# A change to a kernel

A Trainium2 kernel in raw Bass. Each change is traced through the code before it is run; then its result is given, and at the end why.

## The inputs

From the reference program:

~~~python
kernel_name = 'mk_xattn_ffn_d2_seqx_r4_b799e8'
~~~

The reference program's inputs, by name, type and shape:

~~~text
x: float32 [8, 256, 256]
ctx_1024: float32 [8, 256, 256]
mask_BxSxS2_bk1: bool [8, 256, 256]
L0_xattn_Wq: float32 [256, 256]
L0_xattn_bq: float32 [256]
L0_xattn_Wk: float32 [256, 256]
L0_xattn_bk: float32 [256]
L0_xattn_Wv: float32 [256, 256]
L0_xattn_bv: float32 [256]
L0_xattn_Wo: float32 [256, 256]
L0_xattn_bo: float32 [256]
L0_ffn_w_gate: float32 [704, 256]
L0_ffn_w_up: float32 [704, 256]
L0_ffn_w_down: float32 [256, 704]
L1_xattn_W_Q: float32 [256, 1024]
L1_xattn_W_K: float32 [256, 1024]
L1_xattn_W_V: float32 [256, 1024]
L1_xattn_W_O: float32 [1024, 256]
L1_ffn_w1: float32 [256, 1024]
L1_ffn_b1: float32 [1024]
L1_ffn_w2: float32 [1024, 256]
L1_ffn_b2: float32 [256]
~~~

## The kernel

This version passes the check below. Parts that the changes do not touch are left out, as marked.

~~~python
from contextlib import ExitStack
import concourse.bass as bass
from concourse import mybir
F32 = mybir.dt.float32
U8 = mybir.dt.uint8
I32 = mybir.dt.int32
ALU = mybir.AluOpType
ACT = mybir.ActivationFunctionType
AX_X = mybir.AxisListType.X
P = 128
BATCH, SEQ, DM = 8, 256, 256
GROUP = 512
TILES = GROUP // P
GROUPS = BATCH * SEQ // GROUP
KC = DM // P
# ... lines 16 to 19 left out
PAIRS = HEADS * DK1 // P
# ... lines 21 to 23 left out
FC1 = FF1 // P
BLOCK = 16
LN_EPS = 1e-5
CLIP = 1e-12
MASKED = -1.0e30
FIX = 1.5 * 2.0 ** 15
STEP = 0.25
KNOT_BITS, LINE_BITS = -64, 63
LINE_BASE = 2.0 ** 17
LINE_BASE_BITS = (127 + 17) << 23
# ... lines 34 to 43 left out
GELUS = 4
KEYS_AHEAD = 1
AHEAD, BEHIND = 1, 1
# ... lines 47 to 49 left out
HALVES = 2
VALUES = [(t, n) for t in range(TILES) for n in range(2)]
VALUES_FIRST, VALUES_INNER, VALUES_LATE = VALUES[0:3], VALUES[3:4], VALUES[4:8]
QUANTS = HALVES + TILES
UP_ROWS = 2 * FF0 // P
ROWS_A_PIECE = 3
# ... lines 56 to 61 stand in the diff
    def __init__(self):
        self.turns = [0] * 8
        self.place = {}
    def add(self, key, bank):
        self.place[key] = (bank, self.turns[bank])
        self.turns[bank] += 1
class Pass:
    def __init__(self, jobs, ahead):
        self.jobs, self.ahead = jobs, ahead
# ... lines 71 to 74 left out
    jobs = Jobs()
# ... lines 76 to 106 left out
def jobs_last_hidden(jobs):
    for h in range(HALVES):
        jobs.add(("xT3", h), 2 + h)
    for m in range(FC1):
        jobs.add(("f", m), m % 4)
def jobs_last_out(jobs):
    for h in range(HALVES):
        jobs.add(("o2", h), 6 + h)
def jobs_middle(with_weights):
    jobs = Jobs()
    for key, place in zip(VALUES_FIRST, (2, 3, 6)):
        jobs.add(("v1",) + key, place)
    jobs.add(("xT1", 0), 4)
    for key in VALUES_INNER:
# ... lines 121 to 139 left out
    for key, place in zip(VALUES_LATE[1:], (1, 2, 3)):
        jobs.add(("v1",) + key, place)
    for h in range(HALVES):
# ... lines 143 to 148 left out
    for p in range(PAIRS):
        jobs.add(("pv1", p), 6)
    for t in range(TILES):
        jobs.add(("o1", t), 4 + t)
# ... lines 153 to 161 stand in the diff
    return 8 * (quad // 2) + 2 * j + quad % 2
def round_units0(r):
    return range(4 * r, 4 * r + 4)
def unit1(i):
# ... lines 166 to 168 left out
def xattn_ffn_twice(nc, x, ctxT, mask, wq0, bq0, wk0, bk0, wv0, bv0, wo0, wgate, wup, wdown,
                    wq1, wk1, wv1, wo1, w1, b1, w2, b2, ident, spread, out):
    up_jobs = [[(0, r, c) for c in range(KC) for r in range(n, min(n + 2, UP_ROWS))] for n in range(0, UP_ROWS, 2)]
    down_jobs = [[(1, r, c) for c in (n, n + 1) for r in range(KC)] for n in range(0, FC0, 2)]
# ... lines 173 to 179 left out
    middles, crossings = [], []
# ... lines 181 to 184 left out
    closing_pass = next_pass(jobs_last_layer())
    with ExitStack() as ctx:
        def sb(name, shape, dt=F32):
            return ctx.enter_context(nc.sbuf_tensor(name, shape, dt))
# ... lines 189 to 191 left out
        wq0_s, wk0_s = sb("wq0_s", [P, KC, HEADS * DK0]), sb("wk0_s", [P, KC, HEADS * DK0])
        wv0_s, wo0_s = sb("wv0_s", [P, KC, DM]), sb("wo0_s", [P, HEAD_CHUNKS, DM])
        wgu_s = sb("wgu_s", [P, KC, 2, FF0])
        wd_s = sb("wd_s", [P, FC0, DM])
        wq1_s, wk1_s, wv1_s = (sb(n, [P, KC, HEADS * DK1]) for n in ("wq1_s", "wk1_s", "wv1_s"))
        wo1_s = sb("wo1_s", [P, PAIRS, DM])
        w1_s, w2_s = sb("w1_s", [P, KC, FF1]), sb("w2_s", [P, FC1, DM])
        bq0_s, bk0_s, b1_s = sb("bq0_s", [P, KEY_CHUNKS]), sb("bk0_s", [P, KEY_CHUNKS]), sb("b1_s", [P, FC1])
        even_parts, even_rows = sb("even_parts", [P, P // PAD0]), sb("even_rows", [P, 1])
# ... lines 201 to 206 stand in the diff
        x_s, ctxT_s = sb("x_s", [P, TILES, DM]), sb("ctxT_s", [P, KC, GROUP])
        mask_s, maskbias = sb("mask_s", [P, 4, SEQ // 4], I32), sb("maskbias", [P, 4, SEQ])
        res_a = sb("res_a", [P, TILES, DM])
        act_s = sb("act_s", [P, 3, TILES * DM])
        res_b, xn = (act_s[:, n, :].rearrange("p (t d) -> p t d", t=TILES) for n in range(2))
        xnT = act_s[:, 2, :].rearrange("p (c q) -> p c q", c=KC)
        stats, moments = sb("stats", [P, TILES, 6]), sb("moments", [P, TILES, 2])
        var_eps, rstd = sb("var_eps", [P, TILES]), sb("rstd", [P, TILES])
        v0 = sb("v0", [P, TILES, HEADS // 2, 3, DK0])
        big_q, big_k, big_v, big_c = (sb(n, [P, 8, GROUP]) for n in ("big_q", "big_k", "big_v", "big_c"))
        ring = sb("ring", [P, PRING + TRING, 2 * SEQ])
        row_max, row_sum, row_inv = (sb(n, [P, UNITS, 2]) for n in ("row_max", "row_sum", "row_inv"))
        block_max, scale, inv_scale = (sb(n, [P, PIECE // BLOCK]) for n in ("block_max", "scale", "inv_scale"))
        xn0, ffn_out = res_a, xn
        k0, q0 = big_k[:, 0:KEY_CHUNKS, :], big_k[:, KEY_CHUNKS:KEY_CHUNKS + QUADS, :]
        c0, over_sum = big_c[:, 0:HEAD_CHUNKS, :], big_c[:, HEAD_CHUNKS, 0:SEQ]
        q1, k1, c1 = big_k, big_v, big_c
        v1 = big_q[:, :, :].rearrange("p (t n) c -> p t (n c)", t=TILES)
        hT = big_c[:, 0:FC0, :]
# ... lines 226 to 231 stand in the diff
        probs1 = probs + [act_s[:, 2, n * 2 * SEQ:(n + 1) * 2 * SEQ].rearrange("p (a k) -> p a k", a=2) for n in range(PRING1 - PRING)]
        probsT = [ring[:, PRING + n, :].rearrange("p (a q) -> p a q", a=2) for n in range(TRING)]
        flat_ring = ring[:, :, :].rearrange("p n c -> p (n c)")
        fp4_temps = flat_ring[:, 0:1024], flat_ring[:, 1024:2048]
        hid = [flat_ring[:, 2048 + n * FC0 * P:2048 + (n + 1) * FC0 * P] for n in range(2)]
        xn_halves = [act_s[:, 1, n * 2 * DM:(n + 1) * 2 * DM] for n in range(HALVES)]
        up_raw = act_s[:, :, :].rearrange("p a b -> p (a b)")[:, 0:UP_ROWS * DM].rearrange("p (r k) -> p r k", k=DM)
        down_raw = big_c[:, 5:8, :].rearrange("p a b -> p (a b)").rearrange("p (r k) -> p r k", r=KC)
        flat_up = up_raw.rearrange("p r k -> p (r k)")
        weight_pieces = [flat_up[:, n:min(n + PIECE, UP_ROWS * DM)] for n in range(0, UP_ROWS * DM, PIECE)]
        weight_pieces += [down_raw[:, r, 0:FF0] for r in range(KC)]
        wgu_flat = wgu_s[:].rearrange("p c w f -> p c (w f)")
        flat_q = big_q[:, :, :].rearrange("p a b -> p (a b)")
        piece_temps = [flat_q[:, FC0 * DM + n * PIECE:FC0 * DM + (n + 1) * PIECE] for n in range(2)]
# ... lines 246 to 249 left out
        x_loaded, ctx_loaded, mask_loaded = sem("x_loaded"), sem("ctx_loaded"), sem("mask_loaded")
        stored, out_free = sem("stored"), sem("out_free")
        consts_set, fp4_cleared, down_cleared = sem("consts_set"), sem("fp4_cleared"), sem("down_cleared")
# ... lines 253 to 257 left out
        ln_stats, ln_moments, ln_var, ln_rstd, xn_ready = (sem(n) for n in ("ln_stats", "ln_moments", "ln_var", "ln_rstd", "xn_ready"))
# ... lines 259 to 262 left out
        g_fixed, g_knot, g_line, g_low, g_high, y_ready = (sem(n) for n in ("g_fixed", "g_knot", "g_line", "g_low", "g_high", "y_ready"))
        o_bias, o_round, out_ready = sem("o_bias"), sem("o_round"), sem("out_ready")
        def is_filled(at, key):
            return filled[at.jobs.place[key][0]], at.count(key, 1)
        def is_drained(at, key):
            return drained[at.jobs.place[key][0]], at.count(key, 1)
        def psum(at, key):
            return bank[at.jobs.place[key][0]]
        def fill(at, key):
            return filled[at.jobs.place[key][0]]
        def drain(at, key):
            return drained[at.jobs.place[key][0]]
# ... lines 275 to 290 left out
        def _(sp):
# ... lines 292 to 307 left out
            split, end = FF0 // P * P, FF0 // P
# ... lines 309 to 322 left out
            for g in range(GROUPS - 1):
# ... lines 324 to 327 left out
                sp.wait_ge(*is_filled(middles[g], ("v1",) + VALUES_LATE[-1]))
                load_ctx(g + 1)
                store_group(g)
            store_group(GROUPS - 1)
        @block.gpsimd
        def _(pool):
# ... lines 334 to 336 left out
            pool.memset(minus_half[:], -0.5).then_inc(consts_set, 1)
            pool.memset(gelu_bias[:, 0:1], -FIX).then_inc(consts_set, 1)
            pool.memset(gelu_bias[:, 1:2], STEP - FIX).then_inc(consts_set, 1)
            pool.memset(v0[:], 0.0).then_inc(consts_set, 1)
            pool.memset(ones_by_head[:, 1, :], 0.0).then_inc(consts_set, 1)
# ... lines 342 to 348 stand in the diff
                    pool.wait_ge(ln_var, n * HALVES + h + 1)
                    pool.tensor_tensor(rstd[:, half], var_eps[:, half], minus_half[:, half], ALU.pow).then_inc(ln_rstd, 1)
            def mask_to_bias():
                pool.tensor_scalar(maskbias[:], mask_s[:].bitcast(U8), MASKED, None, ALU.mult).then_inc(bias_ready, 1)
            def normalize_heads(g):
                for i in range(UNITS):
                    pool.wait_ge(inv1, g * UNITS + i + 1)
                    for a in range(2):
                        ins = pool.tensor_tensor(probs1[i % PRING1][:, a, :], probs1[i % PRING1][:, a, :],
                                                 row_inv[:, i, a:a + 1].to_broadcast([P, SEQ]), ALU.mult)
                    ins.then_inc(norm1, 1)
            def bias_x(g):
                pool.wait_ge(xn_ready, (0 if g == 0 else 4 * g - 1) * TILES + TILES)
                pool.tensor_tensor(x_s[:], x_s[:], bo0_s[:].unsqueeze(1).to_broadcast([P, TILES, DM]), ALU.add).then_inc(x_biased, 1)
# ... lines 363 to 378 left out
            last = GROUPS - 1
# ... lines 380 to 384 left out
        def _(act):
# ... lines 386 to 396 left out
            def evacuate_weights(at, n):
# ... lines 398 to 407 left out
                act.activation(dst, src, ACT.Copy).then_inc(drain(at, key), 1)
            def evacuate_xT(at, s, h, dst):
                key = (f"xT{s}", h)
                act.wait_ge(*is_filled(at, key))
                act.activation(dst[:, :, 2 * P * h:2 * P * (h + 1)], psum(at, key)[:].rearrange("p (c q) -> p c q", c=KC),
                               ACT.Copy).then_inc(drain(at, key), 1)
            def evacuate_probsT(at, s, u):
                key = (f"t{s}", u)
                act.wait_ge(*is_filled(at, key))
                act.activation(probsT[u % TRING][:, :, :].rearrange("p a q -> p (a q)"), psum(at, key)[:], ACT.Copy).then_inc(drain(at, key), 1)
            def hidden(at, m, buf):
                act.wait_ge(*is_filled(at, ("f", m)))
                act.activation(buf[:, 0, :], psum(at, ("f", m))[:], ACT.Identity, bias=b1_s[:, m:m + 1]).then_inc(drain(at, ("f", m)), 1)
            def hidden_fixed(at, g, m, buf):
                act.wait_ge(*is_drained(at, ("f", m)))
                act.activation(buf[:, 0, :], buf[:, 0, :], ACT.Identity, bias=gelu_bias[:, 2:3]).then_inc(g_fixed, 1)
            def gelu_low(g, m, buf):
                act.wait_ge(g_knot, g * (2 * FC1) + 2 * m + 1)
                act.activation(buf[:, 3, :], buf[:, 2, :], ACT.Gelu, bias=gelu_bias[:, 0:1]).then_inc(g_low, 1)
# ... lines 427 to 432 stand in the diff
                    m = 2 * c + n
                    ins = act.activation(q0[:, m, :], psum(at, ("q0", c))[:], ACT.Identity, bias=query_bias[:, m:m + 1],
                                         scale=query_scale[:, n:n + 1])
                ins.then_inc(drain(at, ("q0", c)), 1)
# ... lines 437 to 447 stand in the diff
                            act.wait_ge(y_ready, g * FC1 + m - GELUS + 1)
                        hidden(at, m, gelu_buf[m % GELUS])
                    u = m - AHEAD
                    if u >= 0:
                        gelu_low(g, u, gelu_buf[u % GELUS])
                    if m < FC1:
# ... lines 454 to 464 stand in the diff
                    act.activation(k0[:, c, :], psum(at, ("k0", c))[:], ACT.Identity, bias=bk0_s[:, c:c + 1]).then_inc(drain(at, ("k0", c)), 1)
            def layer0_inputs(at):
                for h in range(HALVES):
                    evacuate_xT(at, 0, h, xn0T)
# ... lines 469 to 471 left out
            def layer0_heads(at, units, with_weights):
                def exponentials(i):
                    act.wait_ge(max0, units + i + 1)
                    for a in range(2):
                        ins = act.activation(probs0[i % PRING0][:, a, :], psum(at, ("s0", i))[:, a * SEQ:(a + 1) * SEQ], ACT.Exp,
                                             bias=row_max[:, i, a:a + 1], accum_out=row_sum[:, i, a:a + 1])
                    ins.then_inc(drain(at, ("s0", i)), 1)
                def inverse_sum(w):
                    act.wait_ge(*is_filled(at, ("pv0", w)))
                    act.activation(over_sum, psum(at, ("pv0", w))[:, SEQ:2 * SEQ], ACT.Identity, bias=two[:], scale=-1.0).then_inc(over_sum_ready, 1)
# ... lines 482 to 507 left out
            def layer1_exp(at, i):
                act.wait_ge(*is_drained(at, ("s1", i)))
                for a in range(2):
                    ins = act.activation(probs1[i % PRING1][:, a, :], probs1[i % PRING1][:, a, :], ACT.Exp, scale=-1.0,
                                         bias=row_max[:, i, a:a + 1], accum_out=row_sum[:, i, a:a + 1])
# ... lines 513 to 515 left out
            def fp4_and_layer1(at, g):
# ... lines 517 to 568 left out
                for p in range(1, PAIRS):
                    now, last = pair_units(p), pair_units(p - 1)
# ... lines 571 to 589 left out
            layer0_inputs(opening_pass)
            piece_steps(0)
            act.wait_ge(query_mask, 6)
            for c in range(KEY_CHUNKS):
                layer0_query(opening_pass, c)
            piece_steps(1)
            act.wait_ge(consts_set, 8)
            layer0_heads(opening_pass, 0, True)
            act.wait_ge(rest_loaded, 16 * 5)
# ... lines 599 to 609 stand in the diff
                return ap.rearrange("p (b e) -> p b e", b=nb)
            def quantize_scale(src, signal, k):
                n, done = src.shape[-1], SCALE_OPS * k
                nb = n // BLOCK
                bm, sc, inv = block_max[:, 0:nb], scale[:, 0:nb], inv_scale[:, 0:nb]
                dve.tensor_reduce(bm, blocks_of(src, nb), AX_X, ALU.max, apply_absolute_value=True).then_inc(signal, 1)
                dve.wait_ge(signal, done + 1)
                dve.tensor_scalar(sc, bm, 1.0 / 6.0, 1e-12, ALU.mult, ALU.max).then_inc(signal, 1)
# ... lines 618 to 620 left out
                dve.scalar_tensor_tensor(blocks_of(src, nb), blocks_of(src, nb), TIES_DOWN, inv.unsqueeze(2).to_broadcast([P, nb, BLOCK]),
                                         ALU.mult, ALU.mult).then_inc(signal, 1)
            def quantize_round(val, size, sized, signal, k):
# ... lines 624 to 629 left out
                dve.scalar_tensor_tensor(val, size, LEAST_STEPS, val, ALU.max, ALU.subtract, reverse1=True).then_inc(signal, 1)
# ... lines 631 to 647 left out
            def ln_variance(n, h):
                done = n * TILES + 2 * h + 2
                dve.wait_ge(ln_stats, done)
                dve.memset(holder[:, 0:1], 0.0)
                for t in (2 * h, 2 * h + 1):
                    dve.bn_aggr(moments[:, t, :], stats[:, t, :]).then_inc(ln_moments, 1)
                dve.wait_ge(ln_moments, done)
                dve.tensor_scalar(var_eps[:, 2 * h:2 * h + 2], moments[:, 2 * h:2 * h + 2, 1], LN_EPS, None, ALU.add).then_inc(ln_var, 1)
            def ln_normalize(n, h, src, dst):
                dve.wait_ge(ln_rstd, n * HALVES + h + 1)
                for t in (2 * h, 2 * h + 1):
                    dve.tensor_scalar(dst[:, t, :], src[:, t, :], moments[:, t, 0:1], rstd[:, t:t + 1],
                                      ALU.subtract, ALU.mult).then_inc(xn_ready, 1)
            def layernorm(n, src, dst):
                for t in range(TILES):
                    ln_tile(n, t, src)
                for h in range(HALVES):
                    ln_variance(n, h)
                for h in range(HALVES):
                    ln_normalize(n, h, src, dst)
            def residual_and_ln_tile(at, name, t, before, after, n):
                dve.wait_ge(*is_filled(at, (name, t)))
                dve.tensor_tensor(after[:, t, :], psum(at, (name, t))[:, 0:DM], before[:, t, :], ALU.add).then_inc(drain(at, (name, t)), 1)
                dve.wait_ge(*is_drained(at, (name, t)))
                ln_tile(n, t, after)
            def gelu(at, g):
                def bits(ap):
                    return ap.bitcast(I32)
                for m in range(FC1 + BEHIND):
                    u = m - BEHIND
                    if u >= 0:
                        prev, line = gelu_buf[u % GELUS], g * (3 * FC1) + 3 * u
                        dve.wait_ge(g_high, g * FC1 + u + 1)
                        dve.tensor_tensor(prev[:, 2, :], prev[:, 2, :], prev[:, 3, :], ALU.subtract).then_inc(g_line, 1)
                    if m < FC1:
                        buf = gelu_buf[m % GELUS]
                        dve.wait_ge(g_fixed, g * FC1 + m + 1)
                        dve.tensor_scalar(bits(buf[:, 2, :]), bits(buf[:, 0, :]), KNOT_BITS, None, ALU.bitwise_and).then_inc(g_knot, 1)
                    if u >= 0:
                        dve.wait_ge(g_line, line + 1)
                        dve.scalar_tensor_tensor(prev[:, 1, :], prev[:, 1, :], LINE_BASE, prev[:, 2, :], ALU.subtract, ALU.mult).then_inc(g_line, 1)
                    if m < FC1:
                        dve.tensor_scalar(bits(buf[:, 1, :]), bits(buf[:, 0, :]), LINE_BITS, LINE_BASE_BITS, ALU.bitwise_and,
                                          ALU.bitwise_or).then_inc(g_knot, 1)
                    if u >= 0:
                        dve.wait_ge(g_line, line + 2)
# ... lines 694 to 699 stand in the diff
                    dve.wait_ge(*is_filled(at, ("o2", h)))
                    dve.tensor_tensor(ffn_out[:, tiles, :], psum(at, ("o2", h))[:].rearrange("p (t d) -> p t d", t=2),
                                      b2_s[:].unsqueeze(1).to_broadcast([P, 2, DM]), ALU.add).then_inc(drain(at, ("o2", h)), 1)
            def finish_tile(at, g, t):
                dve.wait_ge(*is_drained(at, ("o2", t // 2)))
                dve.tensor_scalar(ffn_out[:, t, :], ffn_out[:, t, :], FIX, FIX, ALU.add, ALU.subtract).then_inc(o_round, 1)
                dve.wait_ge(o_round, g * TILES + t + 1)
                dve.tensor_tensor(res_b[:, t, :], ffn_out[:, t, :], res_b[:, t, :], ALU.add).then_inc(out_ready, 1)
            def layer0_values(at):
                for t in range(TILES):
                    dve.wait_ge(*is_filled(at, ("v0", t)))
                    dve.tensor_tensor(v0[:, t, :, 0:3:2, :], psum(at, ("v0", t))[:, 0:DM].rearrange("p (i n d) -> p i n d", n=2, d=DK0),
                                      bv0_s[:].rearrange("p (i n d) -> p i n d", n=2, d=DK0), ALU.add).then_inc(drain(at, ("v0", t)), 1)
            def over_sums(at, w, group):
                c, b, key = w // 2, w % 2, ("pv0", w)
                dve.wait_ge(over_sum_ready, group * WEIGHTED0 + w + 1)
                dve.tensor_tensor(c0[:, c, b * SEQ:(b + 1) * SEQ], psum(at, key)[:, 0:SEQ], over_sum, ALU.mult).then_inc(drain(at, key), 1)
            def layer0_heads(at, units, finished_group):
# ... lines 718 to 722 left out
                def normalize(u):
# ... lines 724 to 726 left out
                    for a in range(2):
                        ins = dve.tensor_scalar(probs0[u % PRING0][:, a, :], probs0[u % PRING0][:, a, :], row_inv[:, u, a:a + 1], CLIP,
# ... lines 729 to 771 left out
            def fp4_and_layer1(at, g, next_group):
# ... lines 773 to 776 left out
                for t in range(TILES):
                    for n in range(2):
                        dve.wait_ge(*is_drained(at, ("gu", t, n)))
                        dve.wait_ge(*is_filled(at, ("gu", t, 2 + n)))
                        part = hid[t % 2][:, n * HALF_FF:(n + 1) * HALF_FF]
# ... lines 782 to 793 left out
                def masked_maxima(i):
# ... lines 795 to 797 left out
                    for a in range(2):
                        ins = dve.tensor_tensor_reduce(probs1[i % PRING1][:, a, :], psum(at, ("s1", i))[:, a * SEQ:(a + 1) * SEQ],
# ... lines 800 to 809 left out
                def weighted(p):
                    key = ("pv1", p)
                    dve.wait_ge(*is_filled(at, key))
                    dve.tensor_copy(c1[:, p, :], psum(at, key)[:]).then_inc(drain(at, key), 1)
                for p in range(PAIRS):
# ... lines 815 to 826 left out
                    if p < 2:
                        inverse_sums(now[0])
                    inverse_sums(now[1])
                    if p >= 2:
                        weighted(p - 2)
# ... lines 832 to 843 stand in the diff
                        ln_variance(ln4, 0)
                    if t == 2:
                        ln_normalize(ln4, 0, res_b, xn)
                ln_variance(ln4, 1)
                ln_normalize(ln4, 1, res_b, xn)
            def query_masks():
# ... lines 850 to 857 left out
                dve.tensor_scalar(query_scale[:, 0:1], even_rows[:], size, None, ALU.mult).then_inc(query_mask, 1)
                dve.tensor_scalar(query_scale[:, 1:2], even_rows[:], -size, size, ALU.mult, ALU.add).then_inc(query_mask, 1)
                dve.wait_ge(query_mask, 4)
                for n in range(2):
                    half = query_bias[:].rearrange("p (c n) -> p c n", n=2)[:, :, n]
                    dve.tensor_scalar(half, bq0_s[:], query_scale[:, n:n + 1], None, ALU.mult).then_inc(query_mask, 1)
            dve.memset(down_raw[:, :, FF0:FC0 * P], 0.0).then_inc(down_cleared, 1)
            dve.wait_ge(x_loaded, 16)
            layernorm(0, x_s, xn0)
# ... lines 867 to 870 left out
            dve.wait_ge(consts_set, 7)
            layer0_heads(opening_pass, 0, None)
            dve.wait_ge(rest_loaded, 16 * 5)
            quantized_norm(opening_pass, 0)
            for g in range(GROUPS - 1):
                fp4_and_layer1(middles[g], g, g + 1)
                layer0_values(crossings[g])
# ... lines 878 to 890 stand in the diff
                value = at.count(key, 0)
                if not (isinstance(value, int) and value == 0):
                    pe.wait_ge(drained[at.jobs.place[key][0]], value)
            def product(at, key, dst, pairs):
                wait_free(at, key)
                for n, (lhsT, rhs) in enumerate(pairs):
                    ins = pe.matmul(dst, lhsT, rhs, start=(n == 0), stop=(n == len(pairs) - 1))
                ins.then_inc(fill(at, key), 1)
            def transpose_xn(at, s, h, src):
                key = (f"xT{s}", h)
                wait_free(at, key)
                for c in range(KC):
                    for j in range(2):
                        ins = pe.transpose(psum(at, key)[:, 2 * P * c + j * P:2 * P * c + (j + 1) * P], src[:, 2 * h + j, c * P:(c + 1) * P], ident_s[:])
                ins.then_inc(fill(at, key), 1)
            def transpose_probs(at, key, tile):
                wait_free(at, key)
                for a in range(2):
                    for c in range(2):
                        ins = pe.transpose(psum(at, key)[:, c * SEQ + a * P:c * SEQ + (a + 1) * P],
                                           tile[:, a, c * P:(c + 1) * P], ident_s[:])
                ins.then_inc(fill(at, key), 1)
            def transpose_weights(at, n):
                key = ("w", n)
                pe.wait_ge(wrounded, pieces_ready(n))
                wait_free(at, key)
                for j, (w, r, c) in enumerate(weight_jobs[n]):
                    ins = pe.transpose(psum(at, key)[:, j * P:(j + 1) * P], (up_raw, down_raw)[w][:, r, c * P:(c + 1) * P], ident_s[:])
                ins.then_inc(fill(at, key), 1)
# ... lines 920 to 932 stand in the diff
                    product(at, ("f", m), psum(at, ("f", m))[:], [(w1_s[:, c, m * P:(m + 1) * P], xnT[:, c, :]) for c in range(KC)])
            def last_out(at, g, chunks):
                if chunks[0] == 0:
                    for h in range(HALVES):
                        wait_free(at, ("o2", h))
                for m in chunks:
                    pe.wait_ge(y_ready, g * FC1 + m + 1)
                    for t in range(TILES):
                        key, n = ("o2", t // 2), t % 2
                        ins = pe.matmul(psum(at, key)[:, n * DM:(n + 1) * DM], yT[:, m, t * P:(t + 1) * P], w2_s[:, m, :],
                                        start=(m == 0 and n == 0), stop=(m == FC1 - 1 and n == 1))
                        if m == FC1 - 1 and n == 1:
                            ins.then_inc(fill(at, key), 1)
# ... lines 946 to 956 left out
            def layer0_scores(at, r):
# ... lines 958 to 962 left out
                for a in range(2):
                    for u in round_units0(r):
                        quad, b, j = unit0(u)
                        key, rows = ("s0", u), slice(PAD0 * j, PAD0 * (j + 1))
                        ins = pe.matmul(psum(at, key)[:, a * SEQ:(a + 1) * SEQ], q0[rows, quad, b * SEQ + a * P:b * SEQ + (a + 1) * P],
# ... lines 968 to 974 left out
            def layer0_weighted(at, r):
# ... lines 976 to 981 left out
                for summed in range(2):
                    for c in range(2):
                        for u in round_units0(r):
                            j = unit0(u)[2]
                            pair = ones_by_head[:] if summed else v0[:, 2 * b + c, head0(quad, j) // 2, :, :]
                            ins = pe.matmul(psum(at, key)[PAD0 * j:PAD0 * (j + 1), summed * SEQ:(summed + 1) * SEQ], head_columns(pair)[odd],
# ... lines 988 to 990 left out
            def layer1_key(at, m):
                product(at, ("k1", m), psum(at, ("k1", m))[:], [(wk1_s[:, c, m * P:(m + 1) * P], ctxT_s[:, c, :]) for c in range(KC)])
            def layer0_out(at, h):
# ... lines 994 to 996 left out
                for n in range(2):
                    t = 2 * h + n
                    for c in range(HEAD_CHUNKS):
                        ins = pe.matmul(psum(at, key)[:, n * DM:(n + 1) * DM], c0[:, c, t * P:(t + 1) * P], wo0_s[:, c, :],
# ... lines 1001 to 1032 left out
            def layer1_scores(at, p):
# ... lines 1034 to 1036 left out
                for b in range(2):
                    units = pair_units(p)[2 * b:2 * b + 2]
                    for a in range(2):
                        for u in units:
                            j = unit1(u)[2]
                            key, rows = ("s1", u), slice(DK1 * j, DK1 * (j + 1))
                            ins = pe.matmul(psum(at, key)[:, a * SEQ:(a + 1) * SEQ], q1[rows, p, b * SEQ + a * P:b * SEQ + (a + 1) * P],
# ... lines 1044 to 1050 left out
            def layer1_weighted(at, p):
# ... lines 1052 to 1055 left out
                for b in range(2):
                    for c in range(2):
                        for u in pair_units(p)[2 * b:2 * b + 2]:
                            j = unit1(u)[2]
                            head = 2 * p + j
                            ins = pe.matmul(psum(at, key)[DK1 * j:DK1 * (j + 1), b * SEQ:(b + 1) * SEQ],
# ... lines 1062 to 1064 left out
            def fp4_and_layer1(at, g, next_at):
# ... lines 1066 to 1071 left out
                for t in range(TILES + 2):
# ... lines 1073 to 1096 left out
                    if 1 <= t <= TILES:
                        u = t - 1
                        pe.wait_ge(rounded, ROUND_OPS * (g * QUANTS + HALVES + u + 1))
                        for n in range(2):
                            key = ("hT", u, n)
                            wait_free(at, key)
                            for j in range((4, FC0 - 4)[n]):
                                c = 4 * n + j
                                ins = pe.transpose(psum(at, key)[:, j * P:(j + 1) * P], hid[u % 2][:, c * P:(c + 1) * P], ident_s[:])
                            ins.then_inc(fill(at, key), 1)
                for h in range(HALVES):
                    values(at, *VALUES_LATE[2 + h])
                    pe.wait_ge(xn_ready, g * (4 * TILES) + 2 * TILES + 2 * h + 2)
                    transpose_xn(at, 2, h, xn)
                for h in range(HALVES):
                    pe.wait_ge(*is_drained(at, ("xT2", h)))
                for m in range(PAIRS):
                    product(at, ("q1", m), psum(at, ("q1", m))[:], [(wq1_s[:, c, m * P:(m + 1) * P], xnT[:, c, :]) for c in range(KC)])
# ... lines 1115 to 1117 left out
                for p in range(PAIRS):
                    layer1_transposes(at, g, pair_units(p))
                    if p + 2 < PAIRS:
                        layer1_scores(at, p + 2)
                    elif next_at is not None:
                        pe.wait_ge(ctx_loaded, g * 16 + 32)
# ... lines 1124 to 1129 stand in the diff
                        if t == 0 and p >= PAIRS - 2:
                            pe.wait_ge(*is_drained(at, ("pv1", p)))
                        ins = pe.matmul(psum(at, key)[:, 0:DM], c1[:, p, t * P:(t + 1) * P], wo1_s[:, p, :], start=(p == 0), stop=(p == PAIRS - 1))
                    ins.then_inc(fill(at, key), 1)
            pe.wait_ge(consts_set, 4)
# ... lines 1135 to 1139 left out
            layer0_keys(opening_pass, range(KEY_CHUNKS))
            pe.wait_ge(ident_loaded, 16)
            for h in range(HALVES):
                pe.wait_ge(xn_ready, 2 * h + 2)
                transpose_xn(opening_pass, 0, h, xn0)
# ... lines 1145 to 1149 left out
                layer0_values(opening_pass, t)
            pe.wait_ge(wk1_loaded, 16)
            layer0_heads(opening_pass, 0, True)
            for g in range(GROUPS - 1):
# ... lines 1154 to 1160 stand in the diff
                last_out(crossings[g], g, range(6, FC1))
                for m in range(KEYS_AHEAD):
                    layer1_key(crossings[g], m)
# ... lines 1164 to 1171 stand in the diff
    from concourse.bass_utils import run_bass_kernel_spmd
    given = {k: np.asarray(v) for k, v in inputs.items()}
    def head_columns(w):
        padded = np.zeros((w.shape[0], HEADS, PAD0), w.dtype)
# ... lines 1176 to 1182 left out
    arrays = {
        "x": given["x"].reshape(BATCH * SEQ, DM),
# ... lines 1185 to 1216 left out
~~~

## The check

Each version is built for the chip and then run in the instruction-level simulator with its race detector on. The run must end, and the outputs must be finite and agree with the reference within bounds. A version can fail by a data race, a semaphore race, a deadlock, NaN or inf, wrong values, a read of memory that it has not written, or a refusal by the build. The simulator fills memory that was never written with NaN and refuses most reads of bytes that still belong to an earlier tile.

## Change 1, to the kernel above

~~~diff
--- before.py
+++ after.py
@@ -56,6 +56,8 @@
 WEIGHTS_AMONG_HEADS = -(-UP_ROWS // 2)
 WEIGHTS_FROM = 3
 KEY_CHUNKS = HEADS * DK0 // P
+CLOSING = [(m, 0) for m in range(5)] + [(m, 1) for m in range(5)] + [(5, None), (6, None), (7, 0), (7, 1)]
+SECOND_HALF = 5
 HALF_FF = FF0 // 2
 PIECE = ROWS_A_PIECE * DM
 class Jobs:
@@ -153,9 +155,17 @@
     return jobs
 def jobs_last_layer():
     jobs = Jobs()
-    jobs_last_hidden(jobs)
-    jobs_last_out(jobs)
+    for h in range(HALVES):
+        jobs.add(("xT3", h), 4 + h)
+    for m, h in CLOSING:
+        jobs.add(("f", m, h), m % 4)
+    for t in range(TILES):
+        jobs.add(("o2", t), 4 + t)
     return jobs
+def closing_columns(h):
+    return slice(0, GROUP) if h is None else slice(h * GROUP // 2, (h + 1) * GROUP // 2)
+def closing_unit(m):
+    return max(n for n, unit in enumerate(CLOSING) if unit[0] == m)
 def unit0(i):
     return 2 * (i // 16) + i // 4 % 2, i // 8 % 2, i % 4
 def head0(quad, j):
@@ -201,6 +211,7 @@
         query_scale, query_bias = sb("query_scale", [P, 2]), sb("query_bias", [P, QUADS])
         bv0_s, bo0_s, b2_s = sb("bv0_s", [P, DM]), sb("bo0_s", [P, DM]), sb("b2_s", [P, DM])
         ident_s, ones_by_head = sb("ident_s", [P, P]), sb("ones_by_head", [P, 3, DK0])
+        ones_row = sb("ones_row", [1, P])
         holder = sb("holder", [P, 1 + UNITS])
         minus_half = sb("minus_half", [P, TILES])
         gelu_bias, two, unused = sb("gelu_bias", [P, 3]), sb("two", [P, 1]), sb("unused", [P, 2])
@@ -226,6 +237,7 @@
         wk0_padded, wq0_padded = big_c[:, 0:KC, :], big_c[:, KC:2 * KC, :]
         yT = big_q
         gelu_buf = [big[:, 4 * n:4 * n + 4, :] for big, n in ((big_v, 1), (big_c, 0), (big_c, 1), (ring, 0))]
+        closing_buf = [big[:, 4 * n:4 * n + 4, :] for big in (big_v, big_k) for n in range(2)]
         xn0T = ring[:, 4:4 + KC, :]
         probs = [ring[:, n, :].rearrange("p (a k) -> p a k", a=2) for n in range(PRING)]
         probs0 = probs + [big_k[:, n, :].rearrange("p (a k) -> p a k", a=2) for n in range(KEY_CHUNKS + QUADS, 8)]
@@ -342,7 +354,8 @@
             pool.memset(two[:], 2.0).then_inc(consts_set, 1)
             pool.memset(ones_by_head[:, 0:3:2, :], 1.0).then_inc(consts_set, 1)
             pool.memset(gelu_bias[:, 2:3], FIX).then_inc(consts_set, 1)
-            pool.wait_ge(consts_set, 8)
+            pool.memset(ones_row[:], 1.0).then_inc(consts_set, 1)
+            pool.wait_ge(consts_set, 9)
             def ln_power(n):
                 for h in range(HALVES):
                     half = slice(2 * h, 2 * h + 2)
@@ -427,6 +440,45 @@
             def gelu_high(g, m, buf):
                 act.wait_ge(g_low, g * FC1 + m + 1)
                 act.activation(buf[:, 2, :], buf[:, 2, :], ACT.Gelu, bias=gelu_bias[:, 1:2]).then_inc(g_high, 1)
+            def closing(at, g):
+                base = g * FC1
+                def buf(n, part):
+                    m, h = CLOSING[n]
+                    return closing_buf[m % GELUS][:, part, closing_columns(h)]
+                def evacuate(n):
+                    m, h = CLOSING[n]
+                    if m >= GELUS:
+                        act.wait_ge(y_ready, base + closing_unit(m - GELUS) + 1)
+                    act.wait_ge(*is_filled(at, ("f", m, h)))
+                    c = closing_columns(h)
+                    act.activation(buf(n, 0), psum(at, ("f", m, h))[:, 0:c.stop - c.start], ACT.Identity,
+                                   bias=b1_s[:, m:m + 1]).then_inc(drain(at, ("f", m, h)), 1)
+                def fixed(n):
+                    act.wait_ge(*is_drained(at, ("f",) + CLOSING[n]))
+                    act.activation(buf(n, 0), buf(n, 0), ACT.Identity, bias=gelu_bias[:, 2:3]).then_inc(g_fixed, 1)
+                def low(n):
+                    act.wait_ge(g_knot, 2 * base + 2 * n + 1)
+                    act.activation(buf(n, 3), buf(n, 2), ACT.Gelu, bias=gelu_bias[:, 0:1]).then_inc(g_low, 1)
+                def high(n):
+                    act.wait_ge(g_low, base + n + 1)
+                    act.activation(buf(n, 2), buf(n, 2), ACT.Gelu, bias=gelu_bias[:, 1:2]).then_inc(g_high, 1)
+                evacuate_xT(at, 3, 0, xnT)
+                for n in range(len(CLOSING)):
+                    if n == SECOND_HALF:
+                        evacuate_xT(at, 3, 1, xnT)
+                        low(n - 1)
+                        high(n - 1)
+                    evacuate(n)
+                    if n not in (0, SECOND_HALF):
+                        low(n - 1)
+                    fixed(n)
+                    if n not in (0, SECOND_HALF):
+                        high(n - 1)
+                low(len(CLOSING) - 1)
+                high(len(CLOSING) - 1)
+                for t in range(TILES):
+                    act.wait_ge(*is_filled(at, ("o2", t)))
+                    act.activation(ffn_out[:, t, :], psum(at, ("o2", t))[:, 0:DM], ACT.Identity, bias=gelu_bias[:, 2:3]).then_inc(drain(at, ("o2", t)), 1)
             def layer0_query(at, c):
                 act.wait_ge(*is_filled(at, ("q0", c)))
                 for n in range(2):
@@ -437,11 +489,10 @@
             def layer1_key(at, m):
                 act.wait_ge(*is_filled(at, ("k1", m)))
                 act.activation(k1[:, m, :], psum(at, ("k1", m))[:], ACT.Copy).then_inc(drain(at, ("k1", m)), 1)
-            def last_layer(at, g, with_layer0):
+            def last_layer(at, g):
                 for h in range(HALVES):
                     evacuate_xT(at, 3, h, xnT)
-                if with_layer0:
-                    layer0_inputs(at)
+                layer0_inputs(at)
                 for m in range(FC1 + AHEAD):
                     if m < FC1:
                         if m >= GELUS:
@@ -454,11 +505,8 @@
                         hidden_fixed(at, g, m, gelu_buf[m % GELUS])
                     if u >= 0:
                         gelu_high(g, u, gelu_buf[u % GELUS])
-                    if with_layer0 and m >= FC1 + AHEAD - KEY_CHUNKS:
+                    if m >= FC1 + AHEAD - KEY_CHUNKS:
                         layer0_query(at, m - (FC1 + AHEAD - KEY_CHUNKS))
-                if with_layer0:
-                    for m in range(KEYS_AHEAD - 1):
-                        layer1_key(at, m)
             def layer0_keys(at):
                 for c in range(KEY_CHUNKS):
                     act.wait_ge(*is_filled(at, ("k0", c)))
@@ -599,11 +647,11 @@
             for g in range(GROUPS - 1):
                 fp4_and_layer1(middles[g], g)
                 layer0_keys(crossings[g])
-                last_layer(crossings[g], g, True)
+                last_layer(crossings[g], g)
                 layer0_heads(crossings[g], g * UNITS + UNITS, False)
             last = GROUPS - 1
             fp4_and_layer1(middles[last], last)
-            last_layer(closing_pass, last, False)
+            closing(closing_pass, last)
         @block.vector
         def _(dve):
             def blocks_of(ap, nb):
@@ -694,6 +742,64 @@
                         dve.tensor_tensor(prev[:, 1, :], prev[:, 1, :], prev[:, 3, :], ALU.add).then_inc(g_line, 1)
                         dve.wait_ge(g_line, line + 3)
                         dve.tensor_scalar(yT[:, u, :], prev[:, 1, :], FIX, FIX, ALU.add, ALU.subtract).then_inc(y_ready, 1)
+            def closing(sums, at, g):
+                base, ln = g * FC1, g * 4 + 3
+                def buf(n, part):
+                    m, h = CLOSING[n]
+                    return closing_buf[m % GELUS][:, part, closing_columns(h)]
+                def bits(ap):
+                    return ap.bitcast(I32)
+                def knots(n):
+                    dve.wait_ge(g_fixed, base + n + 1)
+                    dve.tensor_scalar(bits(buf(n, 2)), bits(buf(n, 0)), KNOT_BITS, None, ALU.bitwise_and).then_inc(g_knot, 1)
+                def line_part(n):
+                    dve.tensor_scalar(bits(buf(n, 1)), bits(buf(n, 0)), LINE_BITS, LINE_BASE_BITS, ALU.bitwise_and, ALU.bitwise_or).then_inc(g_knot, 1)
+                def difference(n):
+                    dve.wait_ge(g_high, base + n + 1)
+                    dve.tensor_tensor(buf(n, 2), buf(n, 2), buf(n, 3), ALU.subtract).then_inc(g_line, 1)
+                def rise(n):
+                    dve.wait_ge(g_knot, 2 * base + 2 * n + 2)
+                    dve.wait_ge(g_line, 3 * base + 3 * n + 1)
+                    dve.scalar_tensor_tensor(buf(n, 1), buf(n, 1), LINE_BASE, buf(n, 2), ALU.subtract, ALU.mult).then_inc(g_line, 1)
+                def value(n):
+                    m, h = CLOSING[n]
+                    dve.wait_ge(g_line, 3 * base + 3 * n + 2)
+                    dve.tensor_tensor(buf(n, 1), buf(n, 1), buf(n, 3), ALU.add).then_inc(g_line, 1)
+                    dve.wait_ge(g_line, 3 * base + 3 * n + 3)
+                    dve.tensor_scalar(yT[:, m, closing_columns(h)], buf(n, 1), FIX, FIX, ALU.add, ALU.subtract).then_inc(y_ready, 1)
+                def end(n):
+                    difference(n)
+                    rise(n)
+                    value(n)
+                def step(n):
+                    if n == SECOND_HALF:
+                        end(n - 1)
+                    if n in (0, SECOND_HALF):
+                        knots(n)
+                        line_part(n)
+                    else:
+                        difference(n - 1)
+                        knots(n)
+                        rise(n - 1)
+                        line_part(n)
+                        value(n - 1)
+                for t in range(2):
+                    residual_and_ln_tile(sums, "o1", t, res_b, res_b, ln)
+                ln_variance(ln, 0)
+                ln_normalize(ln, 0, res_b, xn)
+                residual_and_ln_tile(sums, "o1", 2, res_b, res_b, ln)
+                step(0)
+                step(1)
+                residual_and_ln_tile(sums, "o1", 3, res_b, res_b, ln)
+                ln_variance(ln, 1)
+                step(2)
+                ln_normalize(ln, 1, res_b, xn)
+                for n in range(3, len(CLOSING)):
+                    step(n)
+                end(len(CLOSING) - 1)
+                for t in range(TILES):
+                    dve.wait_ge(*is_drained(at, ("o2", t)))
+                    dve.scalar_tensor_tensor(res_b[:, t, :], ffn_out[:, t, :], FIX, res_b[:, t, :], ALU.subtract, ALU.add).then_inc(out_ready, 1)
             def output_bias(at):
                 for h in range(HALVES):
                     tiles = slice(2 * h, 2 * h + 2)
@@ -832,12 +938,13 @@
                     inverse_sums(now[2])
                 inverse_sums(UNITS - 1)
                 evacuate_probsT(UNITS - 4)
-                ln4 = g * 4 + 3
-                if next_group is not None:
-                    dve.wait_ge(x_loaded, next_group * 16 + 16)
-                    layernorm(g * 4 + 3, x_s, xn0)
-                    dve.wait_ge(xn_ready, g * (4 * TILES) + 4 * TILES)
-                    ln4 = g * 4 + 4
+                if next_group is None:
+                    closing(at, closing_pass, g)
+                    return
+                dve.wait_ge(x_loaded, next_group * 16 + 16)
+                layernorm(g * 4 + 3, x_s, xn0)
+                dve.wait_ge(xn_ready, g * (4 * TILES) + 4 * TILES)
+                ln4 = g * 4 + 4
                 for t in range(TILES):
                     residual_and_ln_tile(at, "o1", t, res_b, res_b, ln4)
                     if t == 1:
@@ -878,13 +985,7 @@
                 gelu(crossings[g], g)
                 layer0_heads(crossings[g], g * UNITS + UNITS, g)
                 quantized_norm(crossings[g], g + 1)
-            last = GROUPS - 1
-            fp4_and_layer1(middles[last], last, None)
-            at = closing_pass
-            gelu(at, last)
-            output_bias(at)
-            for t in range(TILES):
-                finish_tile(at, last, t)
+            fp4_and_layer1(middles[GROUPS - 1], GROUPS - 1, None)
         @block.tensor
         def _(pe):
             def wait_free(at, key):
@@ -920,13 +1021,39 @@
             def pieces_ready(n):
                 rows = min(2 * n + 2, UP_ROWS)
                 return ROUND_OPS * (-(-rows // ROWS_A_PIECE) if n < WEIGHTS_AMONG_HEADS else len(weight_pieces))
-            def last_hidden(at, ln, with_layer0):
+            def closing_hidden(at, units):
+                for m, h in units:
+                    product(at, ("f", m, h), psum(at, ("f", m, h))[:, 0:GROUP if h is None else GROUP // 2],
+                            [(w1_s[:, c, m * P:(m + 1) * P], xnT[:, c, closing_columns(h)]) for c in range(KC)])
+            def closing_half(at, g, h):
+                pe.wait_ge(xn_ready, (g * 4 + 3) * TILES + 2 * h + 2)
+                transpose_xn(at, 3, h, xn)
+                pe.wait_ge(*is_drained(at, ("xT3", h)))
+            def closing_first(at, g):
+                closing_half(at, g, 0)
+                closing_hidden(at, CLOSING[0:2])
+            def closing(at, g):
+                closing_hidden(at, CLOSING[2:SECOND_HALF])
+                closing_half(at, g, 1)
+                closing_hidden(at, CLOSING[SECOND_HALF:])
+                for t in range(TILES):
+                    wait_free(at, ("o2", t))
+                    pe.matmul(psum(at, ("o2", t))[:, 0:DM], ones_row[:], b2_s[0:1, :], start=True, stop=False)
+                for m in range(FC1):
+                    for t in range(TILES):
+                        if t % 2 == 0:
+                            h = t // 2 if (m, 0) in CLOSING else None
+                            pe.wait_ge(y_ready, g * FC1 + CLOSING.index((m, h)) + 1)
+                        key = ("o2", t)
+                        ins = pe.matmul(psum(at, key)[:, 0:DM], yT[:, m, t * P:(t + 1) * P], w2_s[:, m, :], start=False, stop=(m == FC1 - 1))
+                        if m == FC1 - 1:
+                            ins.then_inc(fill(at, key), 1)
+            def last_hidden(at, ln):
                 for h in range(HALVES):
                     pe.wait_ge(xn_ready, ln * TILES + 2 * h + 2)
                     transpose_xn(at, 3, h, xn)
-                if with_layer0:
-                    for h in range(HALVES):
-                        transpose_xn(at, 0, h, xn0)
+                for h in range(HALVES):
+                    transpose_xn(at, 0, h, xn0)
                 for h in range(HALVES):
                     pe.wait_ge(*is_drained(at, ("xT3", h)))
                 for m in range(FC1):
@@ -1124,6 +1251,8 @@
                         layer0_keys(next_at, [p + 2 - PAIRS])
                     layer1_weighted(at, p)
                 for t in range(TILES):
+                    if t == TILES - 1 and next_at is None:
+                        closing_first(closing_pass, g)
                     key = ("o1", t)
                     wait_free(at, key)
                     for p in range(PAIRS):
@@ -1154,7 +1283,7 @@
                 fp4_and_layer1(middles[g], g, crossings[g])
                 for t in range(TILES):
                     layer0_values(crossings[g], t)
-                last_hidden(crossings[g], g * 4 + 4, True)
+                last_hidden(crossings[g], g * 4 + 4)
                 layer0_queries(crossings[g])
                 last_out(crossings[g], g, range(6))
                 layer0_scores(crossings[g], 0)
@@ -1164,8 +1293,8 @@
                 layer0_heads(crossings[g], g + 1, False)
             last = GROUPS - 1
             fp4_and_layer1(middles[last], last, None)
-            last_hidden(closing_pass, last * 4 + 3, False)
-            last_out(closing_pass, last, range(FC1))
+            pe.wait_ge(consts_set, 9)
+            closing(closing_pass, last)
 def kernel(**inputs):
     import numpy as np
     import concourse.bacc as bacc
~~~

### Trace

1. Hunks in diff order.
- Constants: `CLOSING` (14 units) and `SECOND_HALF = 5`.
- `jobs_last_layer`: `xT3` on banks 4, 5; `f` units on banks `m % 4`; `o2` per tile on banks 4..7. New helpers `closing_columns` and `closing_unit`.
- New SBUF `ones_row` [1, 128]. New views `closing_buf`, four buffers of [P, 4, 512] over `big_v` and `big_k`.
- Pool: one more memset on `consts_set`; its own wait rises from 8 to 9.
- ScalarE: new `closing`, touching `g_fixed`, `g_low`, `g_high`, `g_knot`, `y_ready` and the bank semaphores. `last_layer` loses its flag and an empty `KEYS_AHEAD - 1` loop.
- VectorE: new `closing`, called from `fp4_and_layer1` when `next_group is None`; the final `gelu`, `output_bias` and `finish_tile` calls go.
- TensorE: `closing_first` placed before the last `o1` tile; `closing` replaces the last `last_hidden` and `last_out`; the bias enters by a K=1 matmul.

2. Unit numbering, by hand: 0=(0,0), 1=(1,0), 2=(2,0), 3=(3,0), 4=(4,0), 5=(0,1), 6=(1,1), 7=(2,1), 8=(3,1), 9=(4,1), 10=(5,None), 11=(6,None), 12=(7,0), 13=(7,1). `GROUPS` = 2048/512 = 4, so the last g is 3 and `base` = 3·FC1. Earlier groups raise `y_ready` once per m in `gelu`, so it stands at `base` when closing begins. `g_fixed`, `g_low` and `g_high` stand at `base`, `g_knot` at 2·base, `g_line` at 3·base. These match the offsets used in the new waits.

3. Constants. Does the ninth increment upset `act.wait_ge(consts_set, 8)`? The `ones_row` memset is the last of the Pool sequence, and the Trainium skill's page on PSUM describes the GpSimdE queue as strict FIFO, which gives issue order; completion across the eight cores is less clear. The operands those older waits protect come earlier in the list. The new reader, the matmul on `ones_row[:]`, is behind `pe.wait_ge(consts_set, 9)`, which needs all nine. Its own guard is full.

4. PE order at the start. For t = 0, 1, 2, PE issues `o1` and then, at t = 3, `closing_first`: `pe.wait_ge(xn_ready, (g * 4 + 3) * TILES + 2 * h + 2)` with h = 0. Could this block against VectorE, which also needs `o1` tile 3? VectorE does residual tiles 0 and 1, `ln_variance(ln, 0)`, `ln_normalize(ln, 0, ...)`, which gives the two increments without tile 3. Then tile 2, `step(0)`, `step(1)`, and only then tile 3. PE proceeds: `xT3` half 0 on bank 4 after `o1` 0 is drained, then a wait for ScalarE to drain it, `f` (0,0) and (1,0) on banks 0 and 1, then `o1` 3 on bank 7. No loop closes here. The Pool call of `ln_power` for the last group is in lines left out.

5. ScalarE's first trips. `evacuate_xT(at, 3, 0, xnT)`.
- n = 0: `evacuate(0)`, `fixed(0)`; `g_fixed` = base+1.
- VectorE `step(0)`: `knots(0)`, `line_part(0)`; `g_knot` = 2·base+2.
- n = 1: `evacuate(1)`, `low(0)` (needs `g_knot` 2·base+1, met), `fixed(1)`, `high(0)`; `g_high` = base+1.
- VectorE `step(1)`: `difference(0)`, `knots(1)`, `rise(0)`, `line_part(1)`, `value(0)`; `y_ready` = base+1.
- VectorE takes `o1` tile 3, then `step(2)`, which needs `g_high` base+2 and `g_fixed` base+3.
- n = 2: `evacuate(2)`, `low(1)`, `fixed(2)`, `high(1)`. `step(2)` completes and `y_ready` = base+2. `ln_normalize(ln, 1, ...)` follows.
- n = 3: `evacuate(3)`, `low(2)`, `fixed(3)`, `high(2)`; `step(3)` ends with `value(2)`; `y_ready` = base+3.
In all these units m < `GELUS` = 4, so the guard in `evacuate` was not taken.

6. n = 4, unit (4,0): here `if m >= GELUS:` holds with m = 4, and the line is `act.wait_ge(y_ready, base + closing_unit(m - GELUS) + 1)`. What is `closing_unit(0)`? It is `max(n for n, unit in enumerate(CLOSING) if unit[0] == m)`. Units with `unit[0] == 0` are n = 0 and n = 5, so the value is 5 and the wait is for `y_ready` ≥ base+6. The buffer half about to be overwritten, `closing_buf[0]` columns 0:256, was last used by unit 0, whose value needs only base+1. The wait asks for unit 5 as well.

7. Can `y_ready` reach base+6 while ScalarE stands there? Only VectorE's `value(n)` raises it, one per unit in order. `value(3)` runs in `step(4)` behind `difference(3)`, which waits `g_high` ≥ base+4. That comes from `high(3)`, and ScalarE issues it in trip n = 4 after `evacuate(4)`. So `y_ready` stops at base+3. Even unit 5 itself needs `evacuate(5)`, the next trip on the same queue. ScalarE's queue is strict FIFO by the Trainium skill's page on PSUM, and a wait stops what is behind it. ScalarE waits for VectorE, and VectorE in `step(4)` waits for `g_high` base+4 from ScalarE: a cycle on every schedule.

8. Could some other engine release it? PE meanwhile finishes products of units 2..4 (unit 4 on bank 0 after unit 0 is drained), transposes half 1, and stops at `pe.wait_ge(*is_drained(at, ("xT3", h)))`, since ScalarE reaches `evacuate_xT(at, 3, 1, xnT)` only at n = 5. PE raises neither `y_ready` nor `g_high`. SP's final store needs output tiles that are never made. All stop.

9. Does anything fail sooner? New memory up to there: `closing_buf` parts for m = 0, 1 cover `big_v` (`k1`), for m = 2, 3 cover `big_k` (`q1`). Their last readers are PE's scores, issued before the `f` products, and ScalarE writes only after `is_filled` of `f`, which sits on a later matmul; PE matmuls complete in program order. `yT` lies over `v1`, read by `layer1_weighted` before `closing_first`, and is written only after the same chain. `xnT` lies under late probability buffers, whose transposes PE issued before the `xT3` fill. No race shows.

10. Build legality: the K=1 matmul takes `ones_row[:]` [1, 128] and `b2_s[0:1, :]` [1, 256], both at partition 0, with output 256 fp32 columns in one bank. `ones_row` costs 512 bytes per partition; the full space sum cannot be formed, as constants that size the allocations are left out. VectorE's final `scalar_tensor_tensor` reads SBUF only. Nothing looks refused.

11. Weighing. The cycle at unit 4 is certain: a wait for base+6 with `y_ready` able to reach only base+3. It lies in the last group, after everything the passing code already does, and the new accesses before it are ordered. The forecast is a hang: ScalarE at `evacuate(4)`, VectorE at `difference(3)`, PE at the `xT3` half 1 drain.

Verdict before the run: it deadlocks (chance of passing: 3 in 100).

### Result

The version deadlocked.

~~~text
DeadlockException: Deadlock detected!
simulate(): machine quiescent with 7 timeline(s) still parked — deadlock:
  Core 0: ACT waits for DVE, DVE waits for ACT.
  Core 0: ACT is stuck at I-2642 (EventSemaphore, just before kernel.py:454): y_ready (Sem165) is 27 and must be >= 30. DVE I-5999 (TensorScalarPtr, kernel.py:769) would add 1, but comes 6 instructions after I-5989, where DVE is stuck; 10 more instructions would add to it.
  Core 0: DVE is stuck at I-5989 (TensorTensor, kernel.py:759): g_high (Sem164) is 27 and must be >= 28. ACT I-2649 (Activation, kernel.py:464) would add 1, but comes 4 instructions after I-2642, where ACT is stuck; 10 more instructions would add to it.
  Core 0: PL is stuck at I-11216 (EventSemaphore, just after kernel.py:363): barrier_Pool_Activation_PE_DVE_SP_gather (Sem96) is 0 and must be >= 4. ACT I-11207 (Drain, just after kernel.py:481) would add 1, but comes 54 instructions after I-2642, where ACT is stuck; 3 more instructions would add to it.
  Core 0: PE is stuck at I-11119 (EventSemaphore, just before kernel.py:998): drained5 (Sem140) is 147 and must be >= 148. ACT I-2651 (Activation, kernel.py:425) would add 1, but comes 5 instructions after I-2642, where ACT is stuck; 1 more instruction would add to it.
  Core 0: SP is stuck at I-118 (DMACopy, kernel.py:315): out_ready (Sem168) is 12 and must be >= 13. DVE I-6118 (TensorScalarPtr, kernel.py:802) would add 1, but comes 75 instructions after I-5989, where DVE is stuck; 3 more instructions would add to it.
~~~

## Trying a fix

Steps 6 and 7 found this fault: with base 24, ACT's y_ready 27 of 30 is the wait in `evacuate(4)`, and DVE's g_high 27 of 28 is `difference(3)`. `closing_unit` ignores the half; it must name the last earlier unit on the columns overwritten.

~~~diff
--- before.py
+++ after.py
@@ -165,6 +165,6 @@
 def closing_columns(h):
     return slice(0, GROUP) if h is None else slice(h * GROUP // 2, (h + 1) * GROUP // 2)
-def closing_unit(m):
-    return max(n for n, unit in enumerate(CLOSING) if unit[0] == m)
+def closing_unit(m, h):
+    return max(n for n, unit in enumerate(CLOSING) if unit[0] == m and (h is None or unit[1] in (h, None)))
 def unit0(i):
     return 2 * (i // 16) + i // 4 % 2, i // 8 % 2, i % 4
@@ -449,5 +449,5 @@
                     m, h = CLOSING[n]
                     if m >= GELUS:
-                        act.wait_ge(y_ready, base + closing_unit(m - GELUS) + 1)
+                        act.wait_ge(y_ready, base + closing_unit(m - GELUS, h) + 1)
                     act.wait_ge(*is_filled(at, ("f", m, h)))
                     c = closing_columns(h)
~~~

Units 4 and 9 to 13 now wait for units 0, 5, 6, 7, 3 and 8, all published by steps that ScalarE has already fed. The halves do not overlap, so each guard still covers every overwritten column. No memory or increment is added. The risk is a fault behind the hang, in the never-reached second half, the bias matmul on `ones_row` or the final rounding; their counts and bank orders agree on recount. Chance of passing: 88 in 100.

The patched version passed the check.

The run confirms that the cycle at unit 4 is gone and that the later units, the bias matmul and the final rounding pass the check; the patched version was not run on a chip. The patch cures the fault. Each reuse wait now ends at the last earlier unit on the columns overwritten, so it adds no order beyond that and gives up no part of the change. The single call of `closing_unit` is mended.

## Why change 1 failed

The deciding rule comes from the code and the message: an in-order engine must not wait for an increment that depends on its own later instructions. Before the change, `last_layer` waited for `g * FC1 + m - GELUS + 1`. With one full-width unit per `m`, that unit always came earlier in ScalarE's own order.

A chip would hang too: the Trainium skill's page on debugging hangs names unsatisfiable semaphore waits as a cause. Not run on a chip.

The trace in hindsight. Steps 6 and 7 decided it, and both hold. Step 8's account of PE agrees with the message. The accesses in steps 9 and 10 and the `consts_set` change in step 3 stand unaltered in the patched version, and its run raised no fault there in the simulator.

Step 4 left the last group's `ln_power` call to left-out lines, and step 9's account of the last readers leans partly on left-out lines. Step 10 could not form the space total; the build went through to simulation.

To carry over. When a work list is split into halves and a buffer-reuse wait is computed by searching that list, evaluate the wait for every reuse and check that no increment up to the unit it names depends on an instruction that the waiting engine issues after the wait. That the unit comes earlier in the engine's own order is needed but not enough: here `value(3)` runs in `step(4)` behind `knots(4)`, which needs `fixed(4)`, so a wait for unit 3 in `evacuate(4)` would hang as well.
